# A change to a kernel

A Trainium2 kernel in raw Bass. Each change is traced through the code before it is run; then its result is given, and at the end why.

## The inputs

From the reference program:

~~~python
kernel_name = 'mk_gnn_resnorm_d4_gnn_r8_c5eed4'
~~~

The reference program's inputs, by name, type and shape:

~~~text
x: float32 [6250, 256]
src: int32 [100000]
dst: int32 [100000]
edge_attr_3: float32 [100000, 3]
edge_type_16: int32 [100000]
edge_type_20: int32 [100000]
edge_type_32: int32 [100000]
edge_weight1: float32 [100000, 1]
L0_gnn_bases: float32 [8, 256, 256]
L0_gnn_w_comp: float32 [32, 8]
L1_gnn_weight: float32 [16, 256, 256]
L1_gnn_gate_weight: float32 [16, 256, 1]
L2_gnn_W: float32 [256, 256]
L2_gnn_a_src: float32 [8, 32]
L2_gnn_a_dst: float32 [8, 32]
L2_gnn_edge_W: float32 [256, 3]
L2_gnn_edge_b: float32 [256]
L2_gnn_bias: float32 [256]
L3_gnn_weight: float32 [20, 256, 256]
~~~

## The kernel

This version passes the check below. Parts that the changes do not touch are left out, as marked.

~~~python
from contextlib import ExitStack
import concourse.bass as bass
from concourse import mybir
F32 = mybir.dt.float32
F32R = mybir.dt.float32r
I32 = mybir.dt.int32
U8 = mybir.dt.uint8
BF16 = mybir.dt.bfloat16
ALU = mybir.AluOpType
ACT = mybir.ActivationFunctionType
AX = mybir.AxisListType
P = 128
D = 256
HEADS, HD = 8, 32
HROW = HEADS * (HD + 1)
GROW = HEADS + D
W2C = D + 2 * HEADS
BASES = 8
R0, R1, R3 = 32, 16, 20
BIG = 1.0e30
EPS = 1e-5
G = 8
U = 2 * G
RH = 4
RU = RH * G
FIELDS = 9
DST, SRC, T32, T16, T20, NORM, ATTR = range(7)
def build(nc, x, edges, dst_last, bases, w_compT, w1, gate1T, w2, w2T, a_src, a_dst, edge_wT,
          edge_b, bias2, w3, ident_one, out, stop=None):
    N = out.shape[0]
    NWIN = x.shape[0] // P
    NW1 = -(-N // P)
    TILES = edges.shape[0]
    STEPS = TILES + NW1 - 1
    SLOT = -(-STEPS // NW1)
    KP = -(-STEPS // RU) * RU
    KC = -(-KP // P)
    ITERS = KP // U
    RITERS = KP // RU
    QS = P // HEADS
    QM = KP // QS
    NSC = KP * HEADS
    BLK = 4
    assert NWIN % 2 == 0 and KP + G <= KC * P and KP % QS == 0 and QM % BLK == 0 and KP < 256 * 4 and STEPS <= KP <= SLOT * NW1 and NW1 < 64
    table = nc.dram_tensor("table", (NWIN * P, R0 * D), F32).ap()
    w0_dram = nc.dram_tensor("w0_dram", (R0, D, D), F32).ap()
    attr_dram = nc.dram_tensor("attr_dram", (KC * P, 9, P), BF16).ap()
    place_dram = nc.dram_tensor("place_dram", (KP // G + 1, G * P), BF16).ap()
    rows_dram = nc.dram_tensor("rows_dram", (KP // G, P, G * GROW), F32).ap()
    gat_table = nc.dram_tensor("gat_table", (NW1 * P, GROW), F32).ap()
    table1 = nc.dram_tensor("table1", (NW1 * P, R1 * D), F32).ap()
    x1_dram = nc.dram_tensor("x1_dram", (NW1 * P, D), F32).ap()
    x2_dram = nc.dram_tensor("x2_dram", (NW1 * P, D), F32).ap()
    with ExitStack() as ctx:
# ... lines 55 to 62 left out
        X = sb("X", [P, NWIN, D])
        A, A_r = sb_both("A", [P, 2 * NSC + 16])
        W, W_r = sb_both("W", [P, 2 * NSC])
        dloc = sb("dloc", [P, KP + G])
        norm = sb("norm", [P, KP + G])
        srcf = sb("srcf", [P, KP])
        types = sb("types", [P, 3, KP], U8)
        idx = sb("idx", [P, KP + RU], I32)
        win = sb("win", [1, KP], U8)
# ... lines 72 to 84 left out
        S = sb("S", [P, G, HEADS])
# ... lines 86 to 89 left out
        gate = sb("gate", [P, 2, R1])
        col = sb("col", [P, 8])
        ps = ctx.enter_context(nc.psum_tensor("ps", [P, 8, 512], F32))
        acc = A[:, 0:NWIN * GROW].rearrange("p (w c) -> p w c", c=GROW)
        UNIT = 3 * 512
        WF = 2 * R1 * D
# ... lines 96 to 103 left out
        place = work[:, 1024:2048].bitcast(BF16).rearrange("p (h c) -> p h c", h=2)
        def w_rel(rels, low):
            return W_r[:, low * WHALF:low * WHALF + 2 * rels * D].rearrange("p (c n) -> p c n", c=2)
# ... lines 107 to 109 left out
        gate_w = work[:, 1536:1536 + 2 * R1].rearrange("p (c r) -> p c r", c=2)
# ... lines 111 to 116 left out
        NR = U
        SB = 3
        last_acc = A[:, 0:NWIN * D].rearrange("p (w c) -> p w c", c=D)
        last_marks = W[:, 0:G * P].rearrange("p (s e) -> p s e", e=P)
        ROWS = N - (NW1 - 1) * P
        f_ring = ring[:, 0:NR, 0:D]
        f_halves = W_r[:, WF:WF + 6 * 2 * D].rearrange("p (s t c) -> p s t c", t=2, c=D)
        NH = 6
        f_marks = W[:, WF + 6 * 2 * D:WF + 6 * 2 * D + G * P].rearrange("p (s e) -> p s e", e=P)
        f_high = W_r[:, 0:WF].rearrange("p (c n) -> p c n", c=2)
        f_low = A_r[:, 0:WF].rearrange("p (c n) -> p c n", c=2)
        f_unit = [A[:, WF + v * 2048:WF + (v + 1) * 2048] for v in range(2)]
        f_raw = [A[:, WF + 4096:WF + 4096 + 1024].rearrange("p (c n) -> p c n", c=2), targets1[:, :].rearrange("p (c n) -> p c n", c=2)]
        f_xin = onehot[:, 0:4, :].rearrange("p (u c) e -> p u (c e)", u=2)
        f_xs = onehot[:, 4:8, :].rearrange("p (u c) e -> p u (c e)", u=2)
        e_marks = A[:, 0:G * P].rearrange("p (s e) -> p s e", e=P)
        w2nat = A[:, 1024:1536].rearrange("p (c a) -> p c a", c=2)
        xb = A[:, 1536:2048].rearrange("p (u c) -> p u c", u=2)
        gat_stage = A[:, 2048:2048 + 2 * W2C].rearrange("p (u c) -> p u c", u=2)
# ... lines 136 to 141 stand in the diff
        alphaT = W[:, 0:NSC]
        keyT = W[:, NSC:2 * NSC]
        maxT = W[:, NSC:2 * NSC]
        penalty = A[:, 0:NSC + 1]
        prefix = A[:, NSC + 8:2 * NSC + 8]
        ex = W[:, NSC:2 * NSC].rearrange("p (k h) -> p k h", h=HEADS)
        span = KC * P
        dl_i = A[0:NW1, 0:TILES].bitcast(I32)
        dl_f = A[0:NW1, 800:800 + TILES]
        k_i = A[0:NW1, 1600:1600 + span].bitcast(I32)
        k_f = A[0:NW1, 2500:2500 + span]
        below = A[0:NW1, 3400:3400 + span]
# ... lines 154 to 158 left out
        wB = A[:, 12300:12300 + KP]
# ... lines 160 to 179 left out
        Xflat = X[:, :, :].rearrange("p w c -> p (w c)")
# ... lines 181 to 201 left out
        (q_copied, q_turned, q_xt_high, q_xt_ready, q_bank_full, q_bank_free, q_unit_full,
         q_w_high) = (sem("q_" + n) for n in q_names)
        q_unit_free = [sem(f"q_unit_free{s}") for s in range(4)]
        q_w_low = sem("q_w_low")
        class Pass:
            def __init__(self, weights, rels, r0, total, spare, ahead):
                self.weights, self.rels, self.r0, self.total, self.ahead = weights, rels, r0, total, ahead
                self.banks = rels * D // 512
                self.norms = {R3: 2}.get(total) if not spare else None
                self.unit_banks = [range(0, -(-self.banks // 2)), range(-(-self.banks // 2), self.banks)]
                assert len(self.unit_banks[0]) * 512 <= UNIT and 2 * rels * D <= WHALF and self.banks <= 6
                self.raw = (A[:, 4 * UNIT:4 * UNIT + 2 * rels * D].rearrange("p (c n) -> p c n", c=2)
# ... lines 214 to 225 stand in the diff
         f_bank_free) = (sem("f_" + n) for n in ("w_high", "w_low", "ln", "var", "std", "normed", "turned", "xt_high", "xt_ready",
                                                 "gate_full", "gate_ready", "bank_full", "bank_free"))
        def passes(weights, total, cuts):
            made, r0 = [], total
            for n in reversed(range(len(cuts))):
                r0 -= cuts[n]
                made.insert(0, Pass(weights, cuts[n], r0, total, n > 0, made[0] if made else None))
            assert r0 == 0
            return made
        p0 = passes(w0_dram, R0, (12, 10, 10))
        p3 = passes(w3, R3, (10, 10))
        before = dict.fromkeys(q_names + ("unit_free",), 0)
        for p in p0 + p3:
            p.before = dict(before)
            for n, more in (("copied", NWIN), ("turned", NWIN), ("xt_high", NWIN), ("xt_ready", NWIN), ("w_high", p.banks),
                            ("bank_full", NWIN * p.banks), ("bank_free", (NWIN + 1) * p.banks), ("unit_full", 2 * NWIN),
# ... lines 242 to 250 stand in the diff
        gs_ready = sem("gs_ready")
        (a_targets, a_ones, a_encps, a_relu, a_hd, a_prod, a_red, a_alpha) = (
            sem("a_" + n) for n in ("targets", "ones", "encps", "relu", "hd", "prod", "red", "alpha"))
        a_attr = [sem(f"a_attr{h}") for h in range(2)]
        a_spill = [sem(f"a_spill{h}") for h in range(RH)]
        m_copied, m_turned, m_evac, m_exp, m_back, m_out, m_cols, m_row = (sem("m_" + n) for n in (
            "copied", "turned", "evac", "exp", "back", "out", "cols", "row"))
        b_row = [sem(f"b_row{h}") for h in range(RH)]
        b_exp, b_mult, b_onehot, b_done, b_added = (sem("b_" + n) for n in (
            "exp", "mult", "onehot", "done", "added"))
        def relational(ps_list, walk_):
            return [(part, p) for p in ps_list for part in ("split", "pass")] + [("walk", walk_)]
        PHASES = ([("setup", None), ("weights", p0[0])] + relational(p0, walk0)[:-1] + [("fused", walk0), ("gat", walk1)] +
                  [("scores", None), ("softmax", None),
                   ("gather_sum", None), ("norm", 2)] + relational(p3, walk3)[:-1] + [("last", walk3)])
# ... lines 266 to 276 left out
        def _(sp):
# ... lines 278 to 281 left out
            def setup(_):
                load(dl_i, dst_last.partition_broadcast(NW1))
                sp.wait_ge(u_wsel, 1)
                for i4 in range(4):
                    sp.dma_start(wsel[i4 * BASES:(i4 + 1) * BASES, i4 * R0:(i4 + 1) * R0], w_compT).then_inc(u_wrow, 16)
                for half in range(2):
# ... lines 288 to 293 left out
                    for n in range(4):
                        sp.wait_ge(u_wevac, 16 * half + 4 * n + 4)
                        for i4 in range(4):
                            i0 = i4 * IB + half * HB + n * 8
                            sp.dma_start(w0_dram[:, i0:i0 + 8, :].rearrange("r i o -> r (i o)"),
                                         wout[i4 * R0:(i4 + 1) * R0, n % 2, :]).then_inc(u_wst[n % 2], 16)
# ... lines 300 to 302 left out
                for c in range(KC):
                    n = min(P, KP + G - c * P)
# ... lines 305 to 307 left out
                load(X[:, :, :], x.rearrange("(w p) c -> p w c", p=P))
                sp.wait_ge(u_attr, 32 * KC)
                sp.wait_ge(loaded, seen[0])
            def load_raw(ps_):
                for c in range(2):
                    load(ps_.raw[:, c, :].rearrange("p (r o) -> p r o", o=D),
                         ps_.weights[ps_.r0:ps_.r0 + ps_.rels, c * P:(c + 1) * P, :].rearrange("r p o -> p r o"))
# ... lines 315 to 317 left out
            def store_table(ps_):
                if ps_.ahead is not None:
                    load_raw(ps_.ahead)
                rows = ps_.table.rearrange("(w p c) -> w p c", p=P, c=ps_.total * D)
                with sp.Fori(0, NWIN // 2) as i:
                    for u in range(2):
                        for v in range(2):
                            s, banks = 2 * u + v, ps_.unit_banks[v]
                            c0 = ps_.r0 * D + banks[0] * 512
                            sp.wait_ge(q_unit_full, i * 4 + (s + 1 + ps_.before["unit_full"]))
                            sp.dma_start(rows[bass.ds(i * 2 + u, 1), :, c0:c0 + len(banks) * 512].squeeze(0),
                                         stage[:, s, 0:len(banks) * 512]).then_inc(q_unit_free[s], 16)
# ... lines 330 to 354 left out
            def norm_loads(layer):
                if layer == 2:
                    load_raw(p3[0])
                    sp.wait_ge(loaded, seen[0])
            def fused_transfers(_):
                tab = walk1.table.rearrange("(w p c) -> w p c", p=P, c=R1 * D)
# ... lines 361 to 371 left out
                def store_unit(q, v):
                    sp.wait_ge(f_bank_free, 8 * q + 4 * v + 4)
# ... lines 374 to 423 left out
            def spill(_):
                sp.wait_ge(a_ones, 1)
                def attributes(i, h):
# ... lines 427 to 429 left out
                    sp.dma_start(place[:, h % 2, :], place_dram[bass.ds(i * RH + h, 1)].squeeze(0).partition_broadcast(P)).then_inc(a_attr[h % 2], 16)
# ... lines 431 to 440 left out
            def take_up(_):
                load(X[:, 0:NW1, :], x2_dram.rearrange("(w p) c -> w p c", p=P).rearrange("w p c -> p w c"))
# ... lines 443 to 449 left out
            def last_stores(wk):
                full = out[0:(NW1 - 1) * P, :].rearrange("(w p) c -> p w c", p=P)
                for p in range(NW1):
# ... lines 453 to 456 left out
                    sp.dma_start(out[bass.ds(at * P, ROWS), :], X[0:ROWS, bass.ds(at, 1), :].squeeze(1)).then_inc(stored, 16)
                sp.dma_start(full[ROWS:P], X[ROWS:P, 0:NW1 - 1, :]).then_inc(stored, 16)
# ... lines 459 to 462 left out
        def _(pool):
# ... lines 464 to 471 left out
                pool.memset(ident[:, :], 0.0).then_inc(u_ident, 1)
                pool.wait_ge(u_ident, 1)
                pool.affine_select(out=ident[:, :], in_=ident[:, :], compare_op=ALU.not_equal, fill=1.0,
                                   base=0, pattern=[[-1, P]], channel_multiplier=1).then_inc(u_ident, 1)
                pool.wait_ge(u_tile, 1)
                for c in range(KC):
                    pool.indirect_dma_start(out=rec[:, c, :, :].rearrange("p f e -> p (f e)").bitcast(I32), out_offset=None,
                                            in_=edges.rearrange("t f e -> t (f e)"),
                                            in_offset=bass.IndirectOffsetOnAxis(ap=tile_i[:, c:c + 1], axis=0)).then_inc(u_rec, 16)
                pool.wait_ge(u_rec, 16 * KC)
            def fused_gathers(wk):
                src = wk.table.rearrange("(a o) -> a o", o=D)
# ... lines 484 to 490 stand in the diff
                with pool.Fori(0, RITERS) as i:
                    for h, place_ in enumerate(score_rows):
                        pool.wait_ge(gs_ready, i * RH + (h + 1))
                        pool.wait_ge(a_spill[h], i * 16 + 16)
                        pool.sem_inc(claimed, 1)
                        for j in range(G):
                            pool.indirect_dma_start(out=place_[:, j, :], out_offset=None, in_=gat_table,
                                                    in_offset=bass.IndirectOffsetOnAxis(ap=ix[:, h, j:j + 1], axis=0)
                                                    ).then_inc(got_half[h], 16)
            def weigh(_):
                with pool.Fori(0, RITERS) as i:
                    for h, half in enumerate(sum_rows):
                        rows = half[:, :, HEADS:GROW].rearrange("p k (h d) -> p k h d", d=HD)
                        pool.wait_ge(b_exp, i * RH + (h + 1))
                        pool.tensor_tensor(rows, rows, half[:, :, 0:HEADS].unsqueeze(3).to_broadcast([P, G, HEADS, HD]),
# ... lines 506 to 508 left out
        def _(dve):
            done = [0]
            def ch(ins):
                ins.then_inc(dve_done, 1)
                done[0] += 1
                dve.wait_ge(dve_done, done[0])
            def setup(_):
# ... lines 516 to 524 left out
                ch(dve.tensor_scalar(junk, dl_f, w128_f, 0.0, ALU.is_lt, ALU.add, accum_out=below_count))
                ch(dve.scalar_tensor_tensor(first_step, w128_f, 1.0 / P, below_count, ALU.mult, ALU.add))
                ch(dve.tensor_scalar(end2, w128_f, float(P), None, ALU.add))
                ch(dve.tensor_scalar(junk, dl_f, end2, 0.0, ALU.is_lt, ALU.add, accum_out=next_count))
                ch(dve.scalar_tensor_tensor(count, next_count, 1.0, below_count, ALU.add, ALU.subtract))
                ch(dve.tensor_scalar(place2[:, 1:2], w128_f, 1.0 / P, None, ALU.mult))
                ch(dve.scalar_tensor_tensor(key, count, 64.0, place2[:, 1:2], ALU.mult, ALU.add))
# ... lines 532 to 537 left out
                ch(dve.tensor_scalar(before_it, ps[0:NW1, 3, 0:NW1], key, 0.0, ALU.is_lt, ALU.add, accum_out=rank))
                ch(dve.tensor_tensor(counts_before, before_it, ps[0:NW1, 3, 64:64 + NW1], ALU.mult))
                ch(dve.tensor_reduce(first2, counts_before, AX.X, ALU.add))
                ch(dve.tensor_tensor(end2, first2, count, ALU.add))
# ... lines 542 to 548 left out
                for c in range(2):
                    n = min(span // 2, KP - c * (span // 2))
# ... lines 551 to 554 left out
                ch(dve.tensor_tensor(tile_f, ps[:, 2, 0:2 * KC].rearrange("p (c t) -> p c t", t=2)[:, :, 0], step_f, ALU.add))
# ... lines 556 to 561 left out
                for f in range(6):
                    for c in range(KC):
                        m, n = f * KC + c, min(P, KP - c * P)
# ... lines 565 to 578 left out
                ch(dve.scalar_tensor_tensor(dloc[:, 0:KP], wB, -float(P), dloc[:, 0:KP], ALU.mult, ALU.add))
                ch(dve.memset(dloc[:, STEPS:KP + G], -1.0))
                ch(dve.memset(norm[:, KP:KP + G], 0.0))
                ch(dve.memset(idx[:, KP:KP + RU], 0.0))
            def split(ps_):
                for b in range(ps_.banks):
                    bank = slice(b * 512, (b + 1) * 512)
                    low = w_rel(ps_.rels, 1)[:, :, bank]
                    dve.wait_ge(q_w_high, b + (1 + ps_.before["w_high"]))
                    dve.tensor_tensor(low, ps_.raw[:, :, bank], w_rel(ps_.rels, 0)[:, :, bank].bitcast(F32), ALU.subtract).then_inc(q_w_low, 1)
            def copies(ps_):
                def to_place(window, u):
# ... lines 591 to 593 left out
                    else:
                        dve.tensor_copy(xs[:, u, :], X[:, bass.ds(window, 1), :].squeeze(1)).then_inc(q_copied, 1)
# ... lines 596 to 609 left out
            def window_registers(i, h):
                _, regs = nc.values_load_multi_w_load_instructions(
                    win[0:1, bass.ds(i * U + h * G, G)], engines=[dve.engine], min_val=0, max_val=NWIN - 1,
                    skip_runtime_bounds_check_because="a step's window counts windows that have begun, at most all of them")
                return regs
            def steps(width, weighed, onehot_ready, step_done, added, granted):
# ... lines 616 to 620 left out
                with dve.Fori(0, ITERS) as i:
                    for h in range(2):
                        regs = window_registers(i, h)
                        for j in range(G):
                            dve.wait_ge(step_done, i * U + (h * G + j + 1 + granted))
                            build(bass.ds(i * U + (h * G + j + G), 1), j)
                            dve.wait_ge(added, i * U + (h * G + j + G))
                            a = acc[:, bass.ds(regs[j], 1), 0:width].squeeze(1)
                            dve.tensor_tensor(a, a, ps[:, j, 0:width], ALU.add).then_inc(added, 1)
                dve.wait_ge(added, KP + G)
                dve.wait_ge(onehot_ready, KP + G)
            def register_of(table_, k, most):
                _, (reg,) = nc.values_load_multi_w_load_instructions(
                    table_[0:1, k:k + 1], engines=[dve.engine], min_val=0, max_val=most,
                    skip_runtime_bounds_check_because="the place of a window, one of all")
                return reg
            def row_norm(wk, stage_, p, j, acc_):
                g = stage_ * NW1 + p
                h = f_xin[:, g % 2, :]
                if j == 1:
# ... lines 641 to 643 left out
                    dve.wait_ge(wk.added, min(KP, SLOT * (p + 1)))
                    dve.scalar_tensor_tensor(h, acc_[:, bass.ds(at, 1), :].squeeze(1), 0.0, h if stage_ < 2 else X[:, bass.ds(at, 1), :].squeeze(1),
                                             ALU.max, ALU.add).then_inc(f_ln, 1)
                if j == 2:
                    dve.wait_ge(f_ln, 3 * g + 1)
                    dve.bn_stats(row6[:, g % 2, :], h).then_inc(f_ln, 1)
                if j == 3:
                    dve.wait_ge(f_ln, 3 * g + 2)
                    dve.bn_aggr(moments[:, g % 2, 0:2], row6[:, g % 2, :]).then_inc(f_var, 1)
                if j == 6:
                    dve.wait_ge(f_std, g + 1)
                    dve.reciprocal(moments[:, g % 2, 3:4], moments[:, g % 2, 2:3]).then_inc(f_ln, 1)
            def normalise_row(g):
                if g >= 2:
                    dve.wait_ge(f_x_out[g % 2], 16 * (g // 2))
                    dve.wait_ge(f_turned, g - 1)
# ... lines 660 to 666 stand in the diff
                for k in range(G):
                    mark(k)
                window = register_of(win, 0, NWIN - 1)
                for k in range(NW1 + 1):
                    for j in range(SLOT):
                        s = k * SLOT + j
# ... lines 673 to 685 stand in the diff
            def fused(wk):
                ch(dve.scalar_tensor_tensor(idx[:, 0:KP], srcf[:, :], float(wk.rels), types[:, wk.tcol, :], ALU.mult, ALU.add))
                dve.sem_inc(wk.ix_ready, 1)
                ch(dve.memset(X[:, :, :], 0.0))
                for b in range(8):
                    bank = slice(b * 512, (b + 1) * 512)
                    dve.wait_ge(f_w_high, b + 1)
                    dve.tensor_tensor(f_low[:, :, bank], f_raw[b % 2], f_high[:, :, bank].bitcast(F32), ALU.subtract).then_inc(f_w_low, 1)
                def turned(p):
# ... lines 695 to 701 stand in the diff
                    dve.wait_ge(f_xt_high, p + 1)
                    dve.tensor_tensor(xt_low[:, p % 2, :, :], turned(p), xt_high[:, p % 2, :, :].bitcast(F32), ALU.subtract).then_inc(f_xt_ready, 1)
                def rows(k, j):
                    p = k - 1
                    row_norm(wk, 0, p, j, X)
                    if j == 7:
                        normalise_row(p)
                    if j == 13:
# ... lines 710 to 716 stand in the diff
                dve.sem_inc(wk.ix_ready, 1)
                ch(dve.memset(small[:, :], 0.0))
                ch(dve.memset(enc_w[:, :], 0.0))
                dve.sem_inc(z_zero, 1)
                ch(dve.memset(X[:, :, :], 0.0))
                def bias_part(p):
                    g = NW1 + p
                    dve.wait_ge(f_normed, g + 1)
                    dve.wait_ge(f_x_out[g % 2], 16 * (g // 2))
                    dve.tensor_tensor(xb[:, g % 2, :], f_xs[:, g % 2, :], bias_row, ALU.add).then_inc(g_biased, 1)
                def xt_part(p):
                    if p >= 2:
                        dve.wait_ge(g_out, p - 1)
                    dve.wait_ge(f_turned, NW1 + p + 1)
                    dve.tensor_copy(xt[:, p % 2, :, :], ps[:, SB1, 0:D].rearrange("p (c n) -> p c n", c=2)).then_inc(g_xt, 1)
                def rows(k, j):
                    p = k - 1
                    if k == 1 and j == 0:
                        heads()
                    row_norm(wk, 1, p, j, X)
                    if j == 7:
                        normalise_row(NW1 + p)
                    if j == 8:
# ... lines 740 to 746 stand in the diff
                dve.sem_inc(wk.ix_ready, 1)
                ch(dve.memset(A[:, 0:NWIN * D], 0.0))
                def rows(k, j):
                    p = k - 1
                    g = 2 * NW1 + p
                    row_norm(wk, 2, p, j, last_acc)
                    if j == 7:
                        at = register_of(order, p, NW1 - 1)
# ... lines 755 to 761 stand in the diff
                dve.tensor_scalar(row if to is None else to, row, stat[:, 0, bass.ds(window, 1)],
                                  stat[:, 2, bass.ds(window, 1)], ALU.subtract, ALU.mult).then_inc(done_, 1)
            def residual_norm(layer):
                mean, var, rstd = stat[:, 0, :], stat[:, 1, :], stat[:, 2, :]
                if layer == 2:
                    a = acc[:, :, HEADS:GROW]
                    ch(dve.tensor_scalar(acc[:, :, 0:HEADS], acc[:, :, 0:HEADS], 1e-10, None, ALU.max))
                    ch(dve.reciprocal(acc[:, :, 0:HEADS], acc[:, :, 0:HEADS]))
                    ah = a.rearrange("p w (h d) -> p w h d", d=HD)
                    ch(dve.tensor_tensor(ah, ah, acc[:, :, 0:HEADS].unsqueeze(3).to_broadcast([P, NWIN, HEADS, HD]), ALU.mult))
                    ch(dve.tensor_tensor(X[:, :, :], a, X[:, :, :], ALU.add))
                with dve.Fori(0, NWIN // 2) as i:
                    for u in range(2):
                        dve.bn_stats(row_stats[:, bass.ds(i * 2 + u, 1), :].squeeze(1),
                                     X[:, bass.ds(i * 2 + u, 1), :].squeeze(1)).then_inc(ln_stats, 1)
                dve.wait_ge(ln_stats, NWIN * (layer - 1))
                mean_e, dev_e, mean_o, dev_o = (row_stats[:, :, n] for n in (1, 2, 4, 5))
                ch(dve.tensor_tensor(mean, mean_e, mean_o, ALU.add))
# ... lines 780 to 782 left out
                ch(dve.tensor_tensor(var, dev_e, dev_o, ALU.add))
                ch(dve.scalar_tensor_tensor(var, rstd, D / 4.0, var, ALU.mult, ALU.add))
                ch(dve.tensor_scalar(var, var, 1.0 / D, EPS, ALU.mult, ALU.add))
# ... lines 786 to 802 left out
            def scores(_):
                ch(dve.tensor_copy(idx[:, 0:KP], srcf[:, :]))
# ... lines 805 to 814 left out
                def target_matrices(i, h):
                    dve.wait_ge(a_attr[h % 2], i * (64 * RH // 2) + (h // 2 * 64 + 64))
                    dve.tensor_scalar(targets[h % 2], place[:, h % 2, :], col[:, 7:8], None, ALU.is_equal).then_inc(a_targets, 1)
                target_matrices(0, 0)
                with dve.Fori(0, RITERS) as i:
                    for h in range(RH):
                        def reduce_pair(n, q):
# ... lines 822 to 824 left out
                            dve.tensor_reduce(S[:, 2 * q:2 * q + 2, :], prod[:, q % 2].rearrange("p e (h d) -> p e h d", d=HD + 1),
                                              AX.X, ALU.add).then_inc(a_red, 1)
# ... lines 827 to 840 left out
                        dve.tensor_tensor(alpha[:, bass.ds(i * RU + h * G, G), :], S[:, :, :],
                                          score_rows[h][:, :, 0:HEADS], ALU.add).then_inc(a_alpha, 1)
# ... lines 843 to 845 left out
            def softmax(_):
                ch(dve.memset(X[:, NW1:NWIN, :], 0.0))
# ... lines 848 to 850 left out
                dv = dloc[:, 0:KP].rearrange("p (q m) -> p q m", q=QS)
                with dve.Fori(0, QM // BLK) as i:
                    dve.wait_ge(m_turned, i + 1)
                    for b in range(BLK):
# ... lines 855 to 857 left out
                        ins = dve.tensor_copy(key, dv[:, :, bass.ds(i * BLK + b, 1)].to_broadcast([P, QS, HEADS]))
                    ins.then_inc(m_copied, 1)
# ... lines 860 to 862 left out
                ch(dve.tensor_reduce(col[:, 0:1], penalty[:, 1:NSC], AX.X, ALU.min))
# ... lines 864 to 866 left out
                ch(dve.tensor_tensor_scan(prefix, penalty[:, 0:NSC], alphaT, -BIG, ALU.add, ALU.max))
# ... lines 868 to 875 left out
                ch(dve.tensor_scalar(link, link, -1.0, BIG, ALU.add, ALU.mult))
# ... lines 877 to 881 left out
                def carries(lnk, ends, rev, out_row):
                    ch(dve.tensor_tensor(pen_q, lnk, whole, ALU.add))
# ... lines 884 to 887 left out
                    ch(dve.tensor_tensor_scan(c_hq, a_hq, b_hq, -BIG, ALU.add, ALU.max))
# ... lines 889 to 901 left out
                ch(dve.tensor_tensor_scan(prefix, penalty[:, 0:NSC], alphaT, col[:, 6:7], ALU.add, ALU.max))
                ch(dve.tensor_tensor_scan(maxT[:, ::-1], penalty[:, 1:NSC + 1][:, ::-1], prefix[:, ::-1], -BIG, ALU.add, ALU.max))
# ... lines 904 to 911 left out
                ch(dve.tensor_tensor_scan(maxT[:, ::-1], penalty[:, 1:NSC + 1][:, ::-1], prefix[:, ::-1], col[:, 6:7], ALU.add, ALU.max))
# ... lines 913 to 916 left out
                with dve.Fori(0, QM // BLK) as i:
                    dve.wait_ge(m_back, i + 2)
                    for b in range(BLK):
                        ins = dve.tensor_copy(exq[:, :, bass.ds(i * BLK + b, 1), :].squeeze(2),
                                              ps[:, 2, b * P:(b + 1) * P].rearrange("p (q h) -> p q h", h=HEADS))
                    ins.then_inc(m_out, 1)
# ... lines 923 to 929 left out
        def _(act):
# ... lines 931 to 937 left out
            def split(ps_):
                for b in range(ps_.banks):
                    bank = slice(b * 512, (b + 1) * 512)
                    act.activation(w_rel(ps_.rels, 0)[:, :, bank], ps_.raw[:, :, bank], ACT.Copy).then_inc(q_w_high, 1)
            def evacuate(ps_):
                act.sem_inc(q_bank_free, ps_.banks)
                for s in range(4):
                    act.sem_inc(q_unit_free[s], 16)
                with act.Fori(0, NWIN // 2) as i:
                    for u in range(2):
                        for v in range(2):
                            s = 2 * u + v
                            act.wait_ge(q_unit_free[s], i * 16 + (16 + ps_.before["unit_free"]))
                            for k, b in enumerate(ps_.unit_banks[v]):
                                dst = stage[:, s, k * 512:(k + 1) * 512]
                                act.wait_ge(q_bank_full, i * (2 * ps_.banks) + (u * ps_.banks + b + 1 + ps_.before["bank_full"]))
                                act.activation(dst, ps[:, b, :], ACT.Copy).then_inc(q_bank_free, 1)
                            act.wait_ge(q_bank_free, i * (2 * ps_.banks) + ((u + 1) * ps_.banks + ps_.unit_banks[v][-1] + 1 + ps_.before["bank_free"]))
# ... lines 956 to 958 left out
                act.activation(moments[:, g % 2, 2:3], moments[:, g % 2, 1:2], ACT.Sqrt, bias=eps[:, :]).then_inc(f_std, 1)
            def fused_copies(wk):
                for b in range(8):
                    bank = slice(b * 512, (b + 1) * 512)
                    act.wait_ge(f_raw_in[b % 2], 32 * (b // 2 + 1))
                    act.activation(f_high[:, :, bank], f_raw[b % 2], ACT.Copy).then_inc(f_w_high, 1)
                def gates_of(q):
                    act.wait_ge(f_gate_full, q + 1)
                    act.activation(gate[:, q % 2, :], ps[:, SB, D:D + R1], ACT.Sigmoid).then_inc(f_gate_ready, 1)
                def evacuate_bank(q, b):
                    v = b // 4
                    if b % 4 == 0 and q >= 1:
# ... lines 971 to 977 stand in the diff
                                             ACT.Copy, scale=gate[:, q % 2, 2 * b + i:2 * b + i + 1])
                    ins.then_inc(f_bank_free, 1)
                for k in range(NW1 + 2):
                    p, q = k - 1, k - 2
                    for j in range(SLOT):
                        if 0 <= p < NW1 and j == 5:
# ... lines 984 to 991 stand in the diff
                    deviation(2 * NW1 + p)
            def std(layer):
                act.wait_ge(ln_var, layer - 1)
                act.activation(stat[:, 2, :], stat[:, 1, :], ACT.Sqrt).then_inc(ln_std, 1)
            def gat_copies(wk):
                for p in range(NW1):
                    _, (at,) = nc.values_load_multi_w_load_instructions(
                        order[0:1, p:p + 1], engines=[act.engine], min_val=0, max_val=NW1 - 1,
                        skip_runtime_bounds_check_because="the order is a permutation of the windows")
                    deviation(NW1 + p)
                    act.wait_ge(g_out, p + 1)
                    if p >= 2:
                        act.wait_ge(g_stored[p % 2], 16 * (p // 2))
                    bank = ps[:, SB1 + 1 + p % 2, :]
# ... lines 1006 to 1037 left out
        def _(pe):
# ... lines 1039 to 1063 left out
            def products(ps_):
                high, low = w_rel(ps_.rels, 0), w_rel(ps_.rels, 1)
                def turn_window(n, u):
                    pe.wait_ge(q_copied, n + (1 + ps_.before["copied"]))
                    for c in range(2):
                        ins = pe.transpose(ps[:, 6 + u, c * P:(c + 1) * P], xs[:, u, c * P:(c + 1) * P], ident[:, :])
                    ins.then_inc(q_turned, 1)
                def body(i, more):
                    for u in range(2):
                        pe.wait_ge(q_xt_ready, i * 2 + (u + 1 + ps_.before["xt_ready"]))
                        for b in range(ps_.banks):
                            pe.wait_ge(q_bank_free, i * (2 * ps_.banks) + (u * ps_.banks + b + 1 + ps_.before["bank_free"]))
                            terms = [(xt_high, high, c) for c in range(2)] + [(xt_high, low, c) for c in range(2)] + [(xt_low, high, c) for c in range(2)]
                            for n, (rows, w, c) in enumerate(terms):
                                ins = pe.matmul(ps[:, b, :], rows[:, u, c, :], w[:, c, b * 512:(b + 1) * 512],
                                                start=(n == 0), stop=(n == len(terms) - 1))
                            ins.then_inc(q_bank_full, 1)
                        if more:
                            turn_window(i * 2 + (u + 2), u)
                for u in range(2):
                    turn_window(u, u)
# ... lines 1085 to 1096 stand in the diff
                        pe.wait_ge(f_gate_ready, p)
                    pe.wait_ge(f_normed, p + 1)
                    for c in range(2):
                        ins = pe.transpose(ps[:, SB, c * P:(c + 1) * P], f_xs[:, p % 2, c * P:(c + 1) * P], ident[:, :])
                    ins.then_inc(f_turned, 1)
                def gate_products(q):
                    pe.wait_ge(f_xt_ready, q + 1)
                    for n in range(4):
                        ins = pe.matmul(ps[:, SB, D:D + R1], (xt_high, xt_low)[n // 2][:, q % 2, n % 2, :].bitcast(F32), gate_w[:, n % 2, :],
                                        start=(n == 0), stop=(n == 3))
# ... lines 1107 to 1136 stand in the diff
                    for c in range(2):
                        for k in range(2):
                            ins = pe.matmul(ps[:, 7, 16 * c:16 * c + 16], w2nat[:, k, c * P:(c + 1) * P], small[:, 16 * k:16 * k + 16],
                                            start=(k == 0), stop=(k == 1))
                        ins.then_inc(z_ps, 1)
                def turn_row(p):
                    g = NW1 + p
                    if p >= 1:
                        pe.wait_ge(g_xt, p)
                    pe.wait_ge(f_normed, g + 1)
                    for c in range(2):
                        ins = pe.transpose(ps[:, SB1, c * P:(c + 1) * P], f_xs[:, g % 2, c * P:(c + 1) * P], ident[:, :])
                    ins.then_inc(f_turned, 1)
                def out_row(p):
                    if p == 0:
                        pe.wait_ge(g_moved, 1)
                    if p >= 2:
                        pe.wait_ge(g_row, p - 1)
                        pe.wait_ge(g_hbuf, 2 * (p - 1))
                    pe.wait_ge(g_xt, p + 1)
                    for c in range(2):
                        ins = pe.matmul(ps[:, SB1 + 1 + p % 2, 0:W2C], xt[:, p % 2, c, :], w2ext[:, c, :], start=(c == 0), stop=(c == 1))
                    ins.then_inc(g_out, 1)
                for k in range(NW1 + 1):
                    p = k - 1
# ... lines 1162 to 1168 stand in the diff
                            turn_row(p)
                        if p >= 0 and j == 15:
                            out_row(p)
            def scores(_):
                pe.sem_inc(a_hd, G)
                targets = [onehot, targets1[:, :].rearrange("p (k e) -> p k e", e=P)]
                with pe.Fori(0, RITERS) as i:
                    for h in range(RH):
                        _, regs = nc.values_load_multi_w_load_instructions(
                            win[0:1, bass.ds(i * RU + h * G, G)], engines=[pe.engine], min_val=0, max_val=NWIN - 1,
                            skip_runtime_bounds_check_because="a step's window counts windows that have begun, at most all of them")
                        pe.wait_ge(a_attr[h % 2], i * (64 * RH // 2) + (h // 2 * 64 + 64))
                        for q in range(4):
                            n, e = i * (2 * G) + (h * 4 + q), q % 2
                            pe.wait_ge(a_relu, n + 1)
                            for k in range(2):
                                j = 2 * q + k
                                ins = pe.matmul(ps[:, 2 * e + k, 0:HROW], attrT[:, h % 2, j * P:(j + 1) * P], enc_b[:, :], start=True, stop=True)
                            ins.then_inc(a_encps, 1)
# ... lines 1188 to 1190 left out
                            for k in range(2):
                                j = 2 * q + k
                                ins = pe.matmul(ps[:, 4 + 2 * e + k, 0:HROW], targets[h % 2][:, j, :], hbuf[:, bass.ds(regs[j], 1), :].squeeze(1),
                                                start=True, stop=True)
                            ins.then_inc(a_hd, 1)
            def softmax(_):
                with pe.Fori(0, QM // BLK) as i:
                    pe.wait_ge(m_copied, i + 1)
                    pe.wait_ge(m_evac, i * 2 + 2)
                    for b in range(BLK):
                        pe.transpose(ps[:, 0, b * P:(b + 1) * P], work[:, b * P:(b + 1) * P], ident[:, :])
                        ins = pe.transpose(ps[:, 1, b * P:(b + 1) * P], work[:, 512 + b * P:512 + (b + 1) * P], ident[:, :])
                    ins.then_inc(m_turned, 1)
                one = ident[0:1, 0:1]
                for r in range(2):
                    pe.wait_ge(m_cols, 2 * r + 1)
                    for n in ((0, 1, 2, 3) if r == 0 else (3,)):
                        k = n if r == 0 else 0
                        ins = pe.transpose(ps[0:1, 0, k * P:(k + 1) * P], col[:, n:n + 1], ident[:, :])
                    ins.then_inc(m_row, 1)
                    pe.wait_ge(m_cols, 2 * r + 2)
                    for k, n in (((0, 4), (1, 5), (2, 7)) if r == 0 else ((0, 7),)):
                        ins = pe.transpose(ps[:, 1, k:k + 1], rowv(n, 1), one)
                    ins.then_inc(m_row, 1)
                with pe.Fori(0, QM // BLK) as i:
                    pe.wait_ge(m_exp, i + 1)
                    pe.wait_ge(m_out, i + 1)
                    for b in range(BLK):
                        ins = pe.transpose(ps[:, 2, b * P:(b + 1) * P], work[:, b * P:(b + 1) * P], ident[:, :])
                    ins.then_inc(m_back, 1)
# ... lines 1221 to 1262 left out
~~~

## The check

Each version is built for the chip and then run in the instruction-level simulator with its race detector on. The run must end, and the outputs must be finite and agree with the reference within bounds. A version can fail by a data race, a semaphore race, a deadlock, NaN or inf, wrong values, a read of memory that it has not written, or a refusal by the build. The simulator fills memory that was never written with NaN and refuses most reads of bytes that still belong to an earlier tile.

## Change 1, to the kernel above

~~~diff
--- before.py
+++ after.py
@@ -136,6 +136,7 @@
         bias_row = A[:, 2600:2600 + D]
         part, rest = A[0:96, 3000:3000 + HROW // 2].bitcast(BF16), A[0:96, 3200:3200 + HROW]
         SB1 = 4
+        GROUP0, GROUP1 = (2, 3), (4, 2)
         assert 2048 + 2 * W2C <= 2600
         assert 8 * 512 == R1 * D and WF + 6 * 2 * D + G * P <= 2 * NSC and WF + 4096 + 1024 <= 2 * NSC + 16
         assert NSC + 1280 + 4 * HROW <= 2 * NSC - U * GROW and U * GROW <= NSC
@@ -214,12 +215,18 @@
                             if spare else W[:, WHALF:WHALF + 2 * rels * D].rearrange("p (c n) -> p c n", c=2))
                 self.table = table.rearrange("n c -> (n c)")[0:NWIN * P * total * D]
         class Walk:
-            def __init__(self, name, rounds, rels, tcol, table_):
+            def __init__(self, name, rounds, rels, tcol, table_, group):
+                self.group, self.spaces = group
                 self.rounds, self.rels, self.tcol, self.table = rounds, rels, tcol, table_
                 self.ix_ready, self.onehot_ready, self.step_done, self.added = (
                     sem(f"{name}_{n}") for n in ("ix_ready", "onehot_ready", "step_done", "added"))
             def arrived(self, i):
                 return 16 * (self.rounds + i + 1)
+            def finished(self, s):
+                return s // self.group + 1
+            def place(self, s):
+                slot = s % (self.spaces * self.group)
+                return ps[:, slot // 2, slot % 2 * D:(slot % 2 + 1) * D]
         f_gate_in = sem("f_gate_in")
         f_x_in, f_x_out, f_raw_in, f_unit_free = ([sem(f"f_{n}{u}") for u in range(2)] for n in ("x_in", "x_out", "raw_in", "unit_free"))
         (f_w_high, f_w_low, f_ln, f_var, f_std, f_normed, f_turned, f_xt_high, f_xt_ready, f_gate_full, f_gate_ready, f_bank_full,
@@ -242,9 +249,9 @@
                             ("unit_free", 16 * (NWIN // 2) + 16)):
                 before[n] += more
         NRR = KP // NR
-        walk0 = Walk("s0", 0, R0, 0, p0[0].table)
-        walk1 = Walk("s1", NRR, R1, 1, table1.rearrange("n c -> (n c)"))
-        walk3 = Walk("s3", 2 * NRR, R3, 2, p3[0].table)
+        walk0 = Walk("s0", 0, R0, 0, p0[0].table, GROUP0)
+        walk1 = Walk("s1", NRR, R1, 1, table1.rearrange("n c -> (n c)"), GROUP1)
+        walk3 = Walk("s3", 2 * NRR, R3, 2, p3[0].table, GROUP1)
         g_loaded, g_xt, g_out, g_row, g_hbuf, g_biased, g_moved = (sem("g_" + n) for n in (
             "loaded", "xt", "out", "row", "hbuf", "biased", "moved"))
         g_stored = [sem(f"g_stored{u}") for u in range(2)]
@@ -484,7 +491,7 @@
                 pool.wait_ge(wk.ix_ready, 1)
                 for s in range(KP):
                     if s >= NR:
-                        pool.wait_ge(wk.step_done, s - NR + 1)
+                        pool.wait_ge(wk.step_done, wk.finished(s - NR))
                     pool.indirect_dma_start(out=f_ring[:, s % NR, :], out_offset=None, in_=src,
                                             in_offset=bass.IndirectOffsetOnAxis(ap=idx[:, s:s + 1], axis=0)).then_inc(got[s % NR], 16)
             def scores(_):
@@ -660,7 +667,7 @@
                 dve.wait_ge(f_ln, 3 * g + 3)
                 dve.tensor_scalar(f_xs[:, g % 2, :], f_xin[:, g % 2, :], moments[:, g % 2, 0:1], moments[:, g % 2, 3:4],
                                   ALU.subtract, ALU.mult).then_inc(f_normed, 1)
-            def fused_steps(wk, acc_, marks_, banks, rows):
+            def fused_steps(wk, acc_, marks_, rows):
                 def mark(k):
                     return dve.tensor_scalar(marks_[:, k % G, :], iota[:, :], dloc[:, k:k + 1], norm[:, k:k + 1], ALU.is_equal,
                                              ALU.mult).then_inc(wk.onehot_ready, 1)
@@ -673,13 +680,13 @@
                         if s < KP:
                             if s + 1 < KP:
                                 window_next = register_of(win, s + 1, NWIN - 1)
-                            dve.wait_ge(wk.step_done, s + 1)
+                            dve.wait_ge(wk.step_done, wk.finished(s))
                             if s + G < KP:
                                 mark(s + G)
                             if s:
                                 dve.wait_ge(wk.added, s)
                             a = acc_[:, bass.ds(window, 1), :].squeeze(1)
-                            dve.tensor_tensor(a, a, ps[:, s % banks, 0:D], ALU.add).then_inc(wk.added, 1)
+                            dve.tensor_tensor(a, a, wk.place(s), ALU.add).then_inc(wk.added, 1)
                             window = window_next
                         if k >= 1:
                             rows(k, j)
@@ -695,7 +702,7 @@
                     return ps[:, SB, 0:D].rearrange("p (c n) -> p c n", c=2)
                 def xt_high_part(p):
                     if p >= 2:
-                        dve.wait_ge(f_bank_full, 8 * (p - 1))
+                        dve.wait_ge(f_bank_full, 4 * (p - 1))
                     dve.wait_ge(f_turned, p + 1)
                     dve.tensor_copy(xt_high[:, p % 2, :, :], turned(p)).then_inc(f_xt_high, 1)
                 def xt_low_part(p):
@@ -710,7 +717,7 @@
                         xt_high_part(p)
                     if j == 14:
                         xt_low_part(p)
-                fused_steps(wk, X, f_marks, SB, rows)
+                fused_steps(wk, X, f_marks, rows)
                 dve.wait_ge(f_xt_ready, NW1)
             def gat(wk):
                 ch(dve.scalar_tensor_tensor(idx[:, 0:KP], srcf[:, :], float(wk.rels), types[:, wk.tcol, :], ALU.mult, ALU.add))
@@ -740,7 +747,7 @@
                         bias_part(p)
                     if j == 12:
                         xt_part(p)
-                fused_steps(wk, X, e_marks, SB1, rows)
+                fused_steps(wk, X, e_marks, rows)
                 dve.wait_ge(g_xt, NW1)
             def last(wk):
                 ch(dve.scalar_tensor_tensor(idx[:, 0:KP], srcf[:, :], float(wk.rels), types[:, wk.tcol, :], ALU.mult, ALU.add))
@@ -755,7 +762,7 @@
                         dve.wait_ge(f_ln, 3 * g + 3)
                         dve.tensor_scalar(X[:, bass.ds(at, 1), :].squeeze(1), f_xin[:, g % 2, :], moments[:, g % 2, 0:1], moments[:, g % 2, 3:4],
                                           ALU.subtract, ALU.mult).then_inc(f_normed, 1)
-                fused_steps(wk, last_acc, last_marks, SB1, rows)
+                fused_steps(wk, last_acc, last_marks, rows)
                 dve.wait_ge(f_normed, 3 * NW1)
             def normalise(window, to=None, done_=ln_normed):
                 row = X[:, bass.ds(window, 1), :].squeeze(1)
@@ -971,7 +978,7 @@
                         act.wait_ge(f_unit_free[v], 16 * q)
                     if b == 0:
                         act.wait_ge(f_gate_ready, q + 1)
-                    act.wait_ge(f_bank_full, 8 * q + b + 1)
+                    act.wait_ge(f_bank_full, 4 * q + b // 2 + 1)
                     bank = ps[:, SB + 1 + b % 4, :]
                     for i in range(2):
                         ins = act.activation(f_unit[v][:, (b % 4) * 512 + i * D:(b % 4) * 512 + (i + 1) * D], bank[:, i * D:(i + 1) * D],
@@ -984,8 +991,8 @@
                             deviation(p)
                         if q >= 0 and j == 1:
                             gates_of(q)
-                        if q >= 0 and j >= 2 and j % 2 == 0:
-                            evacuate_bank(q, j // 2 - 1)
+                        if q >= 0 and j % 4 in (2, 3):
+                            evacuate_bank(q, j // 4 * 2 + j % 2)
                 act.wait_ge(f_bank_free, 8 * NW1)
             def last_deviations(_):
                 for p in range(NW1):
@@ -1085,12 +1092,14 @@
                 with pe.Fori(0, NWIN // 2 - 1) as i:
                     body(i, True)
                 body(NWIN // 2 - 1, False)
-            def step(wk, s, marks_, banks):
+            def step(wk, s, marks_):
                 pe.wait_ge(wk.onehot_ready, s + 1)
                 pe.wait_ge(got[s % NR], wk.arrived(s // NR))
-                if s >= banks:
-                    pe.wait_ge(wk.added, s - banks + 1)
-                pe.matmul(ps[:, s % banks, 0:D], marks_[:, s % G, :], f_ring[:, s % NR, :], start=True, stop=True).then_inc(wk.step_done, 1)
+                if s >= wk.spaces * wk.group and s % wk.group == 0:
+                    pe.wait_ge(wk.added, s - (wk.spaces - 1) * wk.group)
+                ins = pe.matmul(wk.place(s), marks_[:, s % G, :], f_ring[:, s % NR, :], start=True, stop=True)
+                if s % wk.group == wk.group - 1 or s == KP - 1:
+                    ins.then_inc(wk.step_done, 1)
             def fused_products(wk):
                 def turn_row(p):
                     if p >= 1:
@@ -1107,30 +1116,31 @@
                     ins.then_inc(f_gate_full, 1)
                 def bank_products(q, b):
                     m = 8 * q + b
-                    if m >= 4:
-                        pe.wait_ge(f_bank_free, m - 3)
+                    if m >= 4 and b % 2 == 0:
+                        pe.wait_ge(f_bank_free, m - 2)
                     terms = [(xt_high, f_high, c) for c in range(2)] + [(xt_high, f_low, c) for c in range(2)] + [(xt_low, f_high, c) for c in range(2)]
                     for n, (rows, w, c) in enumerate(terms):
                         ins = pe.matmul(ps[:, SB + 1 + b % 4, :], rows[:, q % 2, c, :], w[:, c, b * 512:(b + 1) * 512],
                                         start=(n == 0), stop=(n == len(terms) - 1))
-                    ins.then_inc(f_bank_full, 1)
+                    if b % 2:
+                        ins.then_inc(f_bank_full, 1)
                 for k in range(NW1 + 2):
                     p, q = k - 1, k - 2
                     for j in range(SLOT):
                         s = k * SLOT + j
                         if s < KP:
-                            step(wk, s, f_marks, SB)
+                            step(wk, s, f_marks)
                         if q >= 0 and j == 0:
                             pe.wait_ge(f_gate_in, 16)
                             pe.wait_ge(f_w_low, 8)
                             gate_products(q)
-                        if q >= 0 and j % 2 == 1:
-                            bank_products(q, j // 2)
+                        if q >= 0 and j % 4 in (2, 3):
+                            bank_products(q, j // 4 * 2 + j % 2)
                         if 0 <= p < NW1 and j == 10:
                             turn_row(p)
             def last_products(wk):
                 for s in range(KP):
-                    step(wk, s, last_marks, SB1)
+                    step(wk, s, last_marks)
             def gat_products(wk):
                 def head_vectors():
                     pe.wait_ge(g_loaded, head_count[0])
@@ -1162,7 +1172,7 @@
                     for j in range(SLOT):
                         s = k * SLOT + j
                         if s < KP:
-                            step(wk, s, e_marks, SB1)
+                            step(wk, s, e_marks)
                         if k == 0 and j == 8:
                             head_vectors()
                         if p >= 0 and j == 10:
~~~

### Trace

1. Hunks in order.
 - New constants `GROUP0 = (2, 3)` and `GROUP1 = (4, 2)`.
 - `Walk` gains `group`, `spaces`, `finished(s)` and `place(s)`; a step's PSUM place becomes a half bank.
 - The three walks get their groups.
 - Pool's ring wait uses `finished(s - NR)`.
 - `fused_steps` loses `banks`, waits `finished(s)` and reads `wk.place(s)`.
 - `xt_high_part` waits `4 * (p - 1)` on `f_bank_full`; all three callers of `fused_steps` are updated.
 - ACT waits `4 * q + b // 2 + 1` and evacuates at j%4 in (2, 3).
 - PE `step` waits and increments per group; `bank_products` does so per pair, at j%4 in (2, 3).
 - All three callers of `step` are updated.

2. Sizes. The old ACT schedule needs j = 16 to reach b = 7, and the old PE schedule (`j // 2` at odd j) would reach b = 8 at j = 17, so SLOT is 17. The layouts bound KP: `wB` must fit in 16·KP+16 columns, so KP is at least 819; `k_i` (1600 to 2500) keeps KC at 7 or less. With KP a multiple of 32 and QM % 4 == 0, KP = 832. That divides by 2 and by 4, so no group is partial, and `s == KP - 1` coincides with a group end.

3. Places. In walk0 the slots are s % 6, in banks 0, 1, 2, clear of SB = 3 and evacuation banks 4 to 7. In walk1 and walk3 the slots are s % 8, in banks 0 to 3, clear of SB1 = 4, out banks 5 and 6, and bank 7. Each half is 256 fp32, so a matmul stays within one bank and the column range is 0:256 or 256:512.

4. Could the second `start=True` in a bank spoil the first half? The Trainium skill's PSUM page says that `first_mm` clears bits over the bank and not data. Each step is one matmul with no later accumulation, so the first half keeps its sum.

5. Bank reuse and collision. Walk0, s = 6: PE waits `added` >= 6 - 4 = 2, so steps 0 and 1 have been read from bank 0. s = 7 needs no wait, being in the same bank. Middle, s = 400: wait 396, and the bank's earlier steps are 394 and 395. Walk1, s = 8: wait 4, so banks 0 and 1 have been read; s = 828: wait 824, earlier steps 820 to 823. DVE reads step 0 only after `step_done` >= 1, the last matmul of its group. Does the last matmul cover the earlier ones? The TensorE page states that matmuls start and complete in program order. PE's next group lies in another bank or pair, so no bank is written and read together.

6. Marks and ring. `mark(s + G)` overwrites slot s % 8 after the group of s has finished, so its reader is done. Pool gather 16 waits `finished(0)` = 1: four steps done in walk1, two in walk0. Can a group wait on its own marks? Walk1 group 8..11 needs marks 8..11, made at DVE steps 0..3, which need only group 0. Gather s+3 needs the group of s-13, an earlier one. Both close.

7. New cycle question: DVE at step s now waits for PE steps up to s+1 or s+3, and PE interleaves work that waits on DVE. Walk1, k = 1: `turn_row` at j = 10 (s = 27) waits `f_normed` from DVE's rows at j = 7 (s = 24). DVE's add at 24 needs group 24..27. In PE's loop `step(wk, s, e_marks)` precedes `turn_row(p)`, so step 27 is issued first. It fits with nothing to spare.
 `out_row` at j = 15 waits `g_xt` from DVE's j = 12. Worst k = 4: s = 80, group 80..83, and 83 is j = 15, again issued before `out_row`. Other alignments are easier.

8. Remaining waits in gat. `turn_row` also waits `g_xt` p, from the previous window. DVE's `xt_part` waits `f_turned` from j = 10 and an older `g_out`. ACT's `deviation` follows the earlier row's `g_out`, which PE gives at the previous j = 15. DVE's `heads()` at s = 17 follows PE's `head_vectors` at s = 8. The printed wait at the head of `head_vectors` is on loads. No printed cycle.

9. Walk0 with groups of two. Gate products at j = 0 need `f_xt_ready` from DVE at s = 17k - 3, whose group ends by 17k - 2. `turn_row` at j = 10 needs DVE's j = 7, whose group ends by j = 8. Both lie earlier in PE's order.

10. Bank pairs. The j values 2, 3, 6, 7, 10, 11, 14, 15 give b = 0..7 exactly; j = 16 gives none. `f_bank_full` rises 4 per q. ACT at q = 0: b 0 and 1 wait 1, b 6 and 7 wait 4. PE at m = 4 waits `f_bank_free` 2, so b 0 and b 1 have left banks 4 and 5; that also covers m = 5. At m = 8 it waits 6, freeing b 4 and b 5. The pair being written and the pair being read differ.

11. Does pairing block ACT? b 4 now needs b 5, at PE's j = 11, after `turn_row` at j = 10. That needs DVE's j = 7, which needs `f_std` from ACT's j = 5, before b 4. PE at j = 10 needs `f_bank_free` 8q+2, from ACT's j = 2 and 3. `turn_row` also needs `f_gate_ready`, from ACT's j = 1. The order of non-step work on PE (b 0..4, turn, b 5..7) and on ACT (gate, b 0, b 1, deviation, b 2..7) is as it was. `store_unit` still waits counts of four on `f_bank_free`, and each is reached.

12. `xt_high_part(p)` overwrites xt_high[p % 2], used by q = p - 2. That q's last pair brings `f_bank_full` to 4(p - 1), exactly the new wait. At p = 2 that is 4, after q = 0.

13. Phase change. Walk1 writes bank 3 at steps 6 and 7. Its marks come from DVE after walk0's adds. ACT's last gate read precedes the evacuations; the last banks of PE wait on `f_bank_free` counts past it. The printed waits therefore order it.

14. Semaphores and operands. `step_done` is raised by PE alone and `f_bank_full` by PE alone, each to a monotone count, so no two sources meet a wait. The DVE add still has one PSUM input. `place` as a method does not hide the tile of that name, since the tile is used outside the class body.

15. Weighing: no fault was found. The riskiest new access is DVE's wait for a whole group of four while PE's `turn_row` and `out_row` wait on DVE; it closes because `step(wk, s, e_marks)` stands before them at j = 10 and j = 15. The forecast is a pass, with the unprinted SP and head lines as the remaining doubt.

Verdict before the run: it passes the check (chance of passing: 87 in 100).

### Result

The version passed the check. It also gave the right result on a Trainium2 chip.

## Why change 1 passed

A near version failed with a data race:

~~~text
PsumBankConflict: PSUM bank conflict (core 0): DVE READ(ps) and the earlier PE WRITE(ps) both use PSUM bank 1, partitions 0-31, and nothing orders them: the earlier instruction is PE instruction #5190 and engine DVE is only synchronized with PE instructions through #5189.
Prior Instruction I-55872 :  PE Matmult wait:S[got3]>=16 out=[dt.float32@ps_set+768:[[4096, 128], [1, 256]]] in=[dt.float32@ring_set+792:[[4224, 128], [1, 256]], dt.float32@W_set+11648:[[13312, 128], [1, 128]]] start_tensor_calc=True stop_tensor_calc=True tile_size=(128, 128) tile_position=(0, 0) 
[cut]
~~~

From that version to this one:

~~~diff
--- before.py
+++ after.py
@@ -137,5 +137,5 @@
         part, rest = A[0:96, 3000:3000 + HROW // 2].bitcast(BF16), A[0:96, 3200:3200 + HROW]
         SB1 = 4
-        GROUP0, GROUP1 = 3, 4
+        GROUP0, GROUP1 = (2, 3), (4, 2)
         assert 2048 + 2 * W2C <= 2600
         assert 8 * 512 == R1 * D and WF + 6 * 2 * D + G * P <= 2 * NSC and WF + 4096 + 1024 <= 2 * NSC + 16
@@ -217,5 +217,5 @@
         class Walk:
             def __init__(self, name, rounds, rels, tcol, table_, group):
-                self.group = group
+                self.group, self.spaces = group
                 self.rounds, self.rels, self.tcol, self.table = rounds, rels, tcol, table_
                 self.ix_ready, self.onehot_ready, self.step_done, self.added = (
@@ -226,5 +226,5 @@
                 return s // self.group + 1
             def place(self, s):
-                slot = s % (2 * self.group)
+                slot = s % (self.spaces * self.group)
                 return ps[:, slot // 2, slot % 2 * D:(slot % 2 + 1) * D]
         f_gate_in = sem("f_gate_in")
@@ -1096,6 +1096,6 @@
                 pe.wait_ge(wk.onehot_ready, s + 1)
                 pe.wait_ge(got[s % NR], wk.arrived(s // NR))
-                if s >= 2 * wk.group and s % wk.group == 0:
-                    pe.wait_ge(wk.added, s - wk.group)
+                if s >= wk.spaces * wk.group and s % wk.group == 0:
+                    pe.wait_ge(wk.added, s - (wk.spaces - 1) * wk.group)
                 ins = pe.matmul(wk.place(s), marks_[:, s % G, :], f_ring[:, s % NR, :], start=True, stop=True)
                 if s % wk.group == wk.group - 1 or s == KP - 1:
~~~

Several matmuls now share one `step_done` increment, and PE's `added` wait trails by `spaces - 1` whole groups, so PE runs on into the next group while DVE still reads the last one. That is safe only if no bank holds halves of two adjacent groups. `GROUP0, GROUP1 = (2, 3), (4, 2)` ensures it: with `slot // 2`, a group of two fills one bank and a group of four fills two. Before reuse, `pe.wait_ge(wk.added, s - (wk.spaces - 1) * wk.group)` covers every earlier read of those banks: walk0 s = 6 waits 2, walk1 s = 8 waits 4.

The near version had `GROUP0, GROUP1 = 3, 4`. Group 0 took slots 0, 1, 2 (banks 0, 0, 1) and group 1 slots 3, 4, 5 (banks 1, 2, 2). The message's matmul has `S[got3]>=16` and output `ps_set+768`, which is step 3 in the upper half of bank 1. The DVE read is likely step 2, in the lower half; the message does not print that instruction. Step 3 had no `added` wait, because `s >= 2 * wk.group` is false. Later, s = 9 waited only 6, which leaves step 8 in bank 1 unread.

The message's rule is per bank and partitions, not per byte. The Trainium skill's PSUM page agrees: disjoint columns of one bank and quadrant still collide.

The trace in hindsight. The forecast was right. Step 5 decided it: reuse waits, program-order matmuls, and "PE's next group lies in another bank or pair", the property the near version lacked. Recounted: waits 2, 396, 4 and 824; KP = 832 and SLOT = 17; the tight cases s = 27 and s = 83, both issued before the blocking wait.

Step 15 ranked the DVE wait for a group of four as riskiest, whereas the near run shows bank separation breaking; step 5 had closed that.

Step 8 rested partly on left-out lines in `heads()`, and step 15 named the unprinted SP lines as a doubt. The simulator pass settles these for the checker, and the chip gave the right result.

To carry over. When several matmuls share one completion increment and places are half banks, map each group to PSUM banks and check that no bank holds halves of two groups that PE and DVE can touch together. Then check that the reuse wait covers every earlier read of the bank.
